# A change to a kernel

A Trainium2 kernel in raw Bass. Each change is traced through the code before it is run; then its result is given, and at the end why.

## The inputs

The reference program's inputs, by name, type and shape:

~~~text
x: float32 [2, 512, 128]
ctx_1024: float32 [2, 154, 128]
mask_BxS2_bk0: bool [2, 154]
mask_BxS_ik0: int32 [2, 512]
L0_xattn_Wq: float32 [32, 128]
L0_xattn_bq: float32 [32]
L0_xattn_Wk: float32 [32, 128]
L0_xattn_bk: float32 [32]
L0_xattn_Wo: float32 [128, 1024]
L0_xattn_bo: float32 [128]
L0_ffn_ln1_w: float32 [128]
L0_ffn_ln1_b: float32 [128]
L0_ffn_ln2_w: float32 [128]
L0_ffn_ln2_b: float32 [128]
L0_ffn_conv_w: float32 [128, 1, 3]
L0_ffn_attn_w: float32 [128, 384]
L0_ffn_proj_w: float32 [128, 128]
L0_ffn_router_w: float32 [128, 4]
L0_ffn_expert_wv: float32 [4, 128, 1024]
L0_ffn_expert_proj: float32 [4, 512, 128]
L1_xattn_Wq: float32 [128, 1024]
L1_xattn_Wkv: float32 [128, 2048]
L1_xattn_Wout: float32 [1024, 128]
L1_xattn_bout: float32 [128]
L1_ffn_Win: float32 [128, 64]
L1_ffn_bin_: float32 [64]
L1_ffn_W1: float32 [64, 16]
L1_ffn_b1: float32 [64, 16]
L1_ffn_W2: float32 [64, 16]
L1_ffn_b2: float32 [64]
L1_ffn_Wout: float32 [64, 128]
L1_ffn_bout: float32 [128]
~~~

## The kernel

This version passes the check below. Parts that the changes do not touch are left out, as marked.

~~~python
from contextlib import ExitStack
import numpy as np
import concourse.bass as bass
from concourse import mybir
F32 = mybir.dt.float32
BF16 = mybir.dt.bfloat16
I32 = mybir.dt.int32
U8 = mybir.dt.uint8
ALU = mybir.AluOpType
ACT = mybir.ActivationFunctionType
AX = mybir.AxisListType
P = 128
B, T, D = 2, 512, 128
QT = T // P
NT = B * QT
KEYS = 154
# ... lines 17 to 19 left out
HB, HDB = 16, 8
HC, HDC = 16, 64
GH = 8
BANK_HEADS = ((0, 3), (3, 6), (6, 8))
UW = GH * KEYS
# ... lines 25 to 30 stand in the diff
M1 = 64
ROWS = 96
SPLIT = 9 * HDB
# ... lines 34 to 40 stand in the diff
    def __call__(self, ins):
        ins.then_inc(self.sem, 1)
        self.n += 1
    def wait(self):
        self.eng.wait_ge(self.sem, self.n)
class Carve:
    def __init__(self, tensor):
        self.t, self.at = tensor, 0
    def f32(self, cols, rows=P):
        a = self.t[0:rows, self.at:self.at + cols]
        self.at += cols
        return a
    def bf16(self, cols, rows=P):
        return self.f32(cols // 2, rows).bitcast(BF16)
def program(nc, t_in, out):
    ctx = ExitStack()
    with ctx:
        def sb(name, shape, dt=F32):
            return ctx.enter_context(nc.sbuf_tensor(name, shape, dt))
        def sem(name):
            return ctx.enter_context(nc.semaphore(name))
        X = sb("X", [P, NT, D])
        U = sb("U", [P, NT, D])
        XN = sb("XN", [P, NT, D])
        XT = sb("XT", [P, B, T])
        HT = sb("HT", [P, B, T + 2])
        HC2 = sb("HC2", [P, B, T])
        vec = sb("vec", [P, V_N])
        rowv = sb("rowv", [P, R_N, D])
        cst = sb("cst", [P, 3, P])
# ... lines 71 to 74 left out
        onesb = sb("onesb", [P, P], BF16)
# ... lines 76 to 86 left out
        mB = sb("mB", [P, B, HB, QT])
        nmf = sb("nmf", [HB * QT, 3, P])
        nm3 = sb("nm3", [HB * QT, B, 3, P], BF16)
# ... lines 90 to 96 stand in the diff
        WW = sb("WW", [P, GH, D])
        win2 = sb("win2", [P, P])
        cbias = sb("cbias", [P, D])
# ... lines 100 to 118 left out
        BIGW = 22000
# ... lines 120 to 146 left out
        at = c.at
# ... lines 148 to 151 left out
        c.at = at
        PTb = c.f32(8 * T).rearrange("p (n q) -> p n q", n=8)
        assert c.at <= BIGW, c.at
        c = Carve(big)
        wv = c.f32(E * 2 * FF).rearrange("p (e n) -> p e n", e=E)
# ... lines 157 to 164 stand in the diff
        RJ = c.f32(GH * B * T).rearrange("p (j t) -> p j t", j=GH)
        inner = c.f32(2 * B * T).rearrange("p (r t) -> p r t", r=2)
# ... lines 167 to 172 stand in the diff
        F_LN = 26
        F_LATE = 32
# ... lines 175 to 186 left out
        PREC = list(prec_jobs())
# ... lines 188 to 195 left out
        zeroed = sem("zeroed")
        zeroedB = sem("zeroedB")
        zeroedC = sem("zeroedC")
        LNS = ("a", "u", "b", "m", "c", "d")
# ... lines 200 to 203 left out
        ln_T = {n: sem(f"ln_T_{n}") for n in LNS if n != "u"}
        preA_mm, preA_act, ktA_ready = sem("preA_mm"), sem("preA_act"), sem("ktA_ready")
        bqA_ready, bias8_mm = sem("bqA_ready"), sem("bias8_mm")
        kzA_ready, part8_ready, brow_ready, consts_ready = sem("kzA_ready"), sem("part8_ready"), sem("brow_ready"), sem("consts_ready")
# ... lines 208 to 226 left out
        m_ready = [sem(f"m_ready{b}") for b in range(B)]
        st_mm, st_exp, av_step, yg_ready = sem("st_mm"), sem("st_exp"), sem("av_step"), sem("yg_ready")
# ... lines 229 to 236 stand in the diff
            "s_in_mm", "s_in_ready", "relu_ready", "ffn_mm", "ffn_added"))
        stored = sem("stored")
        own_dve = sem("own_dve")
# ... lines 240 to 246 stand in the diff
        PART_PIECES = ((0, 1), (3, 4), (2,))
        LAST = 2
# ... lines 249 to 254 left out
        M_TURN = 32 + 2
        M_MERGE = 32+10
# ... lines 257 to 265 stand in the diff
            if m < M_MERGE:
                return [((0, 1), 2 * (m % 3), s_mm, s_max, m + 1)]
# ... lines 268 to 271 left out
        ident = cst[:, 0, :]
# ... lines 273 to 275 left out
        def _(sp):
# ... lines 277 to 280 left out
            sp.wait_ge(zeroed, 1)
            sp.dma_start(wqA[0:HA * HDA], i["A_Wq"]).then_inc(ld_wq, 16)
            sp.dma_start(cst[:], i["consts"]).then_inc(ld_cst, 16)
            sp.dma_start(mask_words, i["mask_keys"].to_broadcast([HA, B * KEYS // 4])).then_inc(ld_mask, 16)
            sp.dma_start(rowv[:], i["rows"].unsqueeze(0).to_broadcast([P, R_N, D])).then_inc(ld_rows, 16)
            sp.dma_start(maskx[:], i["mask_x"]).then_inc(ld_rows, 16)
            sp.wait_ge(zeroed, Z_EARLY)
# ... lines 288 to 294 left out
            sp.wait_ge(zeroed, Z_WOUT)
            for j in range(2):
                sp.dma_start(woutZ[64 * j:64 * j + 64, :, j, :],
                             i["C_Wout"].rearrange("(c j e) o -> j e c o", j=2, e=HDC)[j]).then_inc(ld_c, 16)
            sp.dma_start(aqkv[:], i["B_qkv"].rearrange("p (s n) -> p s n", s=5)).then_inc(ld_b, 16)
# ... lines 300 to 305 stand in the diff
            for b in range(B):
# ... lines 307 to 310 left out
                for a in range(3):
                    sp.dma_start(ks[b][24 * a:24 * a + 24, :, :],
                                 scr_qk[b, 1].rearrange("a (d h) t -> (a d) h t", h=HB)).then_inc(stack_ready[b], 16)
                    for j in range(3):
                        r = 24 * a + 8 * j
                        sp.dma_start(qs[b][r:r + 8, :, :],
                                     scr_qk[b, 0, a].rearrange("(d h) t -> d h t", h=HB)).then_inc(stack_ready[b], 16)
            for b in range(B):
# ... lines 319 to 322 left out
                sp.dma_start(qs[b][SPLIT:SPLIT + 3, :, :],
                             scr_m[b].rearrange("a (h t) -> a h t", h=HB)).then_inc(m_ready[b], 16)
# ... lines 325 to 330 stand in the diff
            sp.wait_ge(stored, 16 * len(PIECES))
        @block.gpsimd
        def _(pool):
            pool.memset(wqA, 0.0).then_inc(zeroed, 1)
            pool.memset(ctxT[:, :, KEYS:KPAD], 0.0).then_inc(zeroed, 1)
            pool.memset(KzA, 0.0).then_inc(zeroed, 1)
            pool.memset(minus_half[:], -0.5).then_inc(zeroed, 1)
            pool.memset(onesb[:], 1.0).then_inc(zeroed, 1)
            pool.memset(browb, 0.0).then_inc(zeroed, 1)
            for r in range(2):
                pool.memset(PN[r][:, GH * P:BLK * P], 0.0).then_inc(zeroed, 1)
            pool.wait_ge(zeroed, Z_EARLY)
            def ln_rsqrt(name, seqs=range(B), tiles=None):
                for b in seqs:
                    pool.wait_ge(ln_var[name], b + 1)
                    s = slice(*(tiles or (b * QT, b * QT + QT)))
                    pool.tensor_tensor(rstd[:, s], ve[:, s], minus_half[:, s], ALU.pow).then_inc(ln_rstd[name], 1)
            def unit_norms(st, between={}):
                for u in range(UNITS[st]):
                    if u in between:
                        between[u]()
                    pool.wait_ge(unit_rec[st], u + 1)
                    if u >= 2:
                        pool.wait_ge(unit_turned[st], u - 1)
                    r = urec[:, u % 3, :].unsqueeze(2)
                    pn = PN[u % 2]
                    pool.tensor_tensor(pn[:, 0:GH * P].rearrange("p (h k) -> p h k", h=GH),
                                       Pt[u % 3][:, :, 0:KM], r.to_broadcast([P, GH, KM]), ALU.mult).then_inc(unit_norm[st], 1)
                    pool.tensor_tensor(pn[:, GH * P:BLK * P].rearrange("p (h k) -> p h k", h=GH)[:, :, 0:KR],
# ... lines 360 to 365 stand in the diff
            unit_norms("A", {NT - 1: lambda: ln_rsqrt("u", (0,))})
            ln_rsqrt("b", (0,))
            ln_rsqrt("u", (1,))
# ... lines 369 to 395 left out
            pool.wait_ge(zeroedB, 6)
# ... lines 397 to 414 stand in the diff
        def _(dve):
            own = Own(dve, own_dve)
            tile = lambda n: slice(n, n + 1)
            def ln_stats(name, src, b, ready, tiles=None):
                ready()
                lo, hi = tiles or (b * QT, b * QT + QT)
                for n in range(lo, hi):
                    own(dve.bn_stats(stats[:, n, :], src[:, n, :]))
                own.wait()
                for n in range(lo, hi):
                    own(dve.bn_aggr(mv[:, n, :], stats[:, n, :]))
                own.wait()
                s = slice(lo, hi)
                dve.tensor_scalar(ve[:, s], mv[:, s, 1], EPS, None, ALU.add).then_inc(ln_var[name], 1)
            def ln_apply(name, src, dst, b, tiles=None):
                dve.wait_ge(ln_rstd[name], b + 1)
                for n in range(*(tiles or (b * QT, b * QT + QT))):
                    dve.tensor_scalar(dst[:, n, :], src[:, n, :], mv[:, n, 0:1], rstd[:, tile(n)],
                                      ALU.subtract, ALU.mult).then_inc(ln_norm[name], 1)
# ... lines 434 to 477 left out
            def keys_by_head(b):
                dve.tensor_tensor(KzA[0:HA * HDA, b], KTA[:, b:b + 1, :].to_broadcast([32, HA, KEYS]),
                                  vec[0:32, V_HM:V_HM + HA].unsqueeze(2).to_broadcast([32, HA, KEYS]),
                                  ALU.mult).then_inc(kzA_ready, 1)
# ... lines 482 to 484 left out
            own.wait()
            dve.wait_ge(bias8_mm, 1)
            own(dve.scalar_tensor_tensor(bias8, PS[0:HA, 1, 0:B * KEYS], 0.5, mrow, ALU.mult, ALU.add))
            own.wait()
            parts = part8.rearrange("p a b k -> p a (b k)")
            own(dve.tensor_copy(parts[:, 0], bias8))
            own.wait()
            own(dve.tensor_tensor(rest8, bias8, parts[:, 0], ALU.subtract))
            own.wait()
            own(dve.tensor_copy(parts[:, 1], rest8))
            own.wait()
            dve.tensor_tensor(parts[:, 2], rest8, parts[:, 1], ALU.subtract).then_inc(part8_ready, 1)
            def x_plus(b, row):
                s = slice(QT * b, QT * b + QT)
                own(dve.tensor_tensor(X[:, s, :], X[:, s, :], row.unsqueeze(1).to_broadcast([P, QT, D]), ALU.add))
                own.wait()
            def constants():
# ... lines 502 to 507 stand in the diff
                own(dve.tensor_scalar(rowbias[:], rowbias[:], -1.0, 1.0, ALU.mult, ALU.add))
                own.wait()
                own(dve.tensor_scalar(rowbias[:], rowbias[:], -MASK_NEG, None, ALU.mult))
            ln_apply("a", X, XN, 0)
# ... lines 512 to 514 left out
            def ln_u_stats(b):
                ln_stats("u", X, b, lambda: dve.wait_ge(tile_added["A"], QT * b + QT))
            def ln_b_stats(b):
                ln_apply("u", X, U, b)
                ln_stats("b", U, b, lambda: dve.wait_ge(ln_norm["u"], QT * b + QT))
            def convolve(b):
                dve.wait_ge(ln_T["b"], b + 1)
                dve.wait_ge(zeroed, Z_ALL)
# ... lines 523 to 525 left out
                own.wait()
                own(dve.scalar_tensor_tensor(o, h[:, 1:T + 1], vec[:, V_CONV + 1:V_CONV + 2], o, ALU.mult, ALU.add))
                own.wait()
# ... lines 529 to 587 left out
            def normalise_outputs(b):
                for qt in range(QT):
# ... lines 590 to 596 left out
                    dve.tensor_tensor(yn[:, qt].rearrange("p (h d) -> p h d", h=HB), yv[:, :, 0:HDB],
                                      rB[:, n % 2, :].unsqueeze(2).to_broadcast([P, HB, HDB]), ALU.mult).then_inc(y_norm, 1)
            def add_attention(b):
                dve.wait_ge(proj_mm, b + 1)
                s = slice(QT * b, QT * b + QT)
                dve.tensor_tensor(U[:, s, :], PS[:, 5, :].rearrange("p (t d) -> p t d", t=QT), U[:, s, :],
                                  ALU.add).then_inc(attn_added, 1)
            def x_plus_u(b):
                s = slice(QT * b, QT * b + QT)
                own(dve.tensor_tensor(X[:, s, :], X[:, s, :], U[:, s, :], ALU.add))
                own.wait()
            def route(b):
# ... lines 609 to 611 left out
                dve.tensor_copy(lg[:, 0, s], L).then_inc(routed, 1)
                dve.wait_ge(routed, b + 1)
                own(dve.tensor_reduce(mx[:, 0, s], lg[:, 0, s], AX.X, ALU.max))
                own.wait()
                own(dve.tensor_tensor(lg[:, 1, s], lg[:, 0, s], mx[:, 0, s].unsqueeze(2).to_broadcast([P, QT, E]), ALU.is_equal))
                own.wait()
                own(dve.tensor_tensor(lg[:, 2, s], lg[:, 1, s],
                                      rowv[:, R_RANK, 0:QT * E].rearrange("p (n e) -> p n e", e=E), ALU.mult))
# ... lines 620 to 627 stand in the diff
                    dve.tensor_scalar(WW[:, j, :], wout2[:], vec[:, V_W2 + j:V_W2 + j + 1], None, ALU.mult).then_inc(ww_ready, 1)
                dve.tensor_scalar(b2r[:], ones[0:M1, :], vec[0:M1, V_B2:V_B2 + 1], None, ALU.mult).then_inc(b2_ready, 1)
                dve.wait_ge(cb_mm, 1)
                dve.tensor_tensor(cbias[:], PS[:, LN_BANK, 0:D], rowv[:, R_BOUT2, :], ALU.add).then_inc(cb_ready, 1)
            def ln_m(b):
                ln_stats("m", U, b, lambda: dve.wait_ge(attn_added, b + 1))
# ... lines 634 to 654 stand in the diff
            for m in range(M_TURN, M_MERGE):
# ... lines 656 to 665 left out
            add_attention(0)
            ln_m(0)
# ... lines 668 to 698 stand in the diff
                x_plus(1, rowv[:, R_BOUT1, :])
            def ln_d_first():
                ln_apply("d", X, XN, 0)
                dve.wait_ge(ln_norm["d"], QT)
# ... lines 703 to 712 stand in the diff
                def part(i):
                    i.then_inc(inner_ready, 1)
                c = slice(PARTS[b][0] * P, PARTS[b][1] * P)
# ... lines 716 to 728 left out
            def add_last(b):
                for k in PART_PIECES[b]:
                    (lo, hi), bank = PIECES[k]
                    dve.wait_ge(ffn_mm, k + 1)
                    dve.tensor_tensor(X[:, lo:hi, :], PS[:, bank, 0:(hi - lo) * D].rearrange("p (t d) -> p t d", d=D),
                                      X[:, lo:hi, :], ALU.add).then_inc(ffn_added, 1)
            add_tile("C", NT - 2)
# ... lines 736 to 739 left out
            add_tile("C", NT - 1)
# ... lines 741 to 751 left out
        def _(act):
            def copy(dst, src, scale=1.0):
                return act.activation(dst, src, ACT.Copy, scale=scale)
            def ln_out(name, dst, w=None, bias=None, seqs=range(B)):
                for b in seqs:
# ... lines 757 to 759 left out
                    else:
                        act.activation(dst[:, b, :], PS[:, LN_BANK, :], ACT.Identity,
                                       scale=w, bias=bias).then_inc(ln_T[name], 1)
# ... lines 763 to 774 left out
            def copy_A(m0, m1):
                for m in range(m0, m1):
                    kind, b, k = PREA[m]
# ... lines 778 to 786 left out
            def copy_C(n0, n1):
                for n in range(n0, n1):
                    kind, i, _ = PREC[n]
# ... lines 790 to 805 left out
                    elif kind == "vr":
                        g, b = i
                        copy(vwCr[:, b, g, :], PS[:, bank, 0:D]).then_inc(preC_act, 1)
                    else:
                        copy(XN[:, QT * i:QT * i + QT, :].rearrange("p t d -> p (t d)"), PS[:, bank, :]).then_inc(preC_act, 1)
            x_t = t_in["x"].rearrange("b (t p) d -> p b t d", p=P)
            for b in range(B):
                act.dma_start(X[:, QT * b:QT * b + QT, :], x_t[:, b]).then_inc(ld_x[b], 16)
# ... lines 814 to 823 left out
            ln_out("b", HT[:, :, 2:T + 2], *ln1, seqs=(1,))
            copy_C(F_LN, len(PREC))
            act.wait_ge(scr_written[B - 1], 16)
            def turn_outputs(b):
# ... lines 828 to 833 stand in the diff
                act.wait_ge(st_mm, n + 1)
# ... lines 835 to 837 left out
                act.activation(PTb[:, slot:slot + 2, 0:w], PS[:, 2 * pair:2 * pair + 2, 0:w], ACT.Exp,
                               scale=float(HDB) ** -0.5).then_inc(st_exp, 1)
                if n == 2 * S_TAIL + 1:
# ... lines 841 to 855 stand in the diff
                copy(XT[:].rearrange("p b t -> p (b t)")[:, lo * P:hi * P], PS[:, LN_BANK, 0:(hi - lo) * P]).then_inc(ln_T["d"], 1)
            def inner_input(b):
                lo, hi = PARTS[b]
                act.wait_ge(s_in_mm, b + 1)
                act.activation(sT[:, lo * P:hi * P], PS[:, S_BANK[b], 0:(hi - lo) * P], ACT.Identity,
                               bias=vec[:, V_BIN:V_BIN + 1]).then_inc(s_in_ready, 1)
                act.wait_ge(s_in_ready, b + 1)
            def inner_units(b, js):
                c = slice(PARTS[b][0] * P, PARTS[b][1] * P)
                for j in js:
                    act.activation(RJ[:, j, c], sT[:, c], ACT.Relu, scale=vec[:, V_W1 + j:V_W1 + j + 1],
                                   bias=vec[:, V_B1 + j:V_B1 + j + 1]).then_inc(relu_ready, 1)
# ... lines 868 to 881 left out
        def _(pe):
            def mm(o, lhsT, rhs, start=True, stop=True):
                return pe.matmul(o, lhsT, rhs, start=start, stop=stop)
# ... lines 885 to 892 left out
            def units(st, kk, vwm, vwr, between={}):
                n_u, per = UNITS[st], PER[st]
                for u in range(n_u + 3):
                    if u < n_u:
# ... lines 897 to 900 left out
                        for k, (h0, h1) in enumerate(BANK_HEADS):
                            w = (h1 - h0) * KEYS
                            at = hg * UW + h0 * KEYS
# ... lines 904 to 927 left out
                    if 2 <= u <= n_u + 1:
# ... lines 929 to 931 left out
                            pe.wait_ge(unit_PT[st], v)
# ... lines 933 to 939 stand in the diff
                        i.then_inc(unit_turned[st], 1)
                    if u in between:
                        between[u]()
            def fold_A(m0, m1):
                for m in range(m0, m1):
                    kind, b, k = PREA[m]
# ... lines 946 to 962 left out
            def fold_C(n0, n1):
# ... lines 964 to 966 left out
                for n in range(n0, n1):
                    kind, i, _ = PREC[n]
# ... lines 969 to 1025 left out
            def queries_keys(b):
# ... lines 1027 to 1031 left out
                for s in range(4):
                    mm(PS[:, 3 + s, :], aqkv[:, s, :], HC2[:, b, :]).then_inc(qkv_mm, 1)
# ... lines 1034 to 1036 left out
            turn("b", XN, (1,))
            fold_C(F_LN, F_QKV[1])
            queries_keys(1)
# ... lines 1040 to 1046 stand in the diff
                    pe.wait_ge(m_split, b)
                pe.transpose(PS[0:HB * QT, 6, 0:P], mB[:, b].rearrange("p h t -> p (h t)"), ident).then_inc(m_turned, 1)
            def scores_for_maximum(m):
                b, n = divmod(m, 32)
# ... lines 1051 to 1110 left out
            def turn_normalised(b):
                pe.wait_ge(y_norm, QT * b + QT)
                if b:
                    pe.wait_ge(cb_ready, 1)
# ... lines 1115 to 1122 left out
            def logits(b):
                pe.wait_ge(ln_T["m"], b + 1)
                for t in range(QT):
# ... lines 1126 to 1131 stand in the diff
                    for pair in range(2):
                        outputs(s - 1, pair)
# ... lines 1134 to 1159 left out
                elif s == S_LN:
                    turn("m", XN, (0,))
                elif s == S_LN + 1:
# ... lines 1163 to 1210 stand in the diff
                if b:
                    pe.wait_ge(ln_T["d"], b)
# ... lines 1213 to 1216 left out
            def inner_input(b):
                lo, hi = PARTS[b]
                pe.wait_ge(ln_T["d"], b + 1)
                if b == 1:
                    pe.wait_ge(unit_shift["C"], 6 * NT)
                mm(PS[:, S_BANK[b], 0:(hi - lo) * P], win2[:],
                   XT[:].rearrange("p b t -> p (b t)")[:, lo * P:hi * P]).then_inc(s_in_mm, 1)
            def last_outputs(b):
                pe.wait_ge(inner_ready, (GH + 1) * (b + 1))
                for k in PART_PIECES[b]:
                    (lo, hi), bank = PIECES[k]
                    for t in range(lo, hi):
                        i = mm(PS[:, bank, (t - lo) * P:(t - lo) * P + P], inner[:, 0, t * P:t * P + P], wout2[:])
                    i.then_inc(ffn_mm, 1)
            def second_input():
# ... lines 1232 to 1238 stand in the diff
            inner_input(2)
            last_outputs(0)
# ... lines 1241 to 1259 left out
def _layout(a):
# ... lines 1261 to 1272 left out
    vec[0:32, V_BQ], vec[0:32, V_BK] = a["L0_xattn_bq"], a["L0_xattn_bk"]
    vec[0:32, V_HM:V_HM + HA] = np.repeat(np.eye(HA, dtype=f32), HDA, 0)
# ... lines 1275 to 1280 stand in the diff
    q, k, v = w[:, 0:D], w[:, D:2 * D], w[:, 2 * D:3 * D]
    qkv = np.concatenate([q[:, by_dim.ravel()], q[:, turned.ravel()], k[:, by_dim.ravel()], k[:, turned.ravel()], v], 1)
# ... lines 1283 to 1304 left out
~~~

## The check

Each version is built for the chip and then run in the instruction-level simulator with its race detector on. The run must end, and the outputs must be finite and agree with the reference within bounds. A version can fail by a data race, a semaphore race, a deadlock, NaN or inf, wrong values, a read of memory that it has not written, or a refusal by the build. The simulator fills memory that was never written with NaN and refuses most reads of bytes that still belong to an earlier tile.

## Change 1, to the kernel above

~~~diff
--- before.py
+++ after.py
@@ -25,6 +25,8 @@
 BLK = GH + GH // 4
 E, FF = 4, 512
 FC = FF // P
+SLOTS = QT + E - 1
+NS = B * SLOTS
 NEG = -1.0e30
 EPS = 1.0e-5
 MASK_NEG = 1.0e6
@@ -34,7 +36,8 @@
 (V_LN1W, V_LN1B, V_LN2W, V_LN2B, V_CONV, V_W1, V_B1, V_W2, V_BIN, V_B2, V_BQ, V_BK, V_HM) = (
     0, 1, 2, 3, 4, 7, 15, 23, 31, 32, 33, 34, 35)
 V_N = 43
-R_BO, R_BOUT1, R_BOUT2, R_RANK, R_N = 0, 1, 2, 3, 4
+R_BO, R_BOUT1, R_BOUT2, R_RANK, R_SUMS, R_N = 0, 1, 2, 3, 4, 5
+C_OVER, C_SLOT = 32, 64
 class Own:
     def __init__(self, eng, sem):
         self.eng, self.sem, self.n = eng, sem, 0
@@ -90,7 +93,18 @@
         rB = sb("rB", [P, 2, HB])
         lg = sb("lg", [P, 4, NT, E])
         mx = sb("mx", [P, 2, NT])
-        onehot = sb("onehot", [P, NT, E])
+        chosen = sb("chosen", [P, B, QT + 1, E], BF16)
+        beforeb = sb("beforeb", [P, P], BF16)
+        over = sb("over", [P, E, QT])
+        sums = sb("sums", [P, 2 * E, E * QT])
+        place = sb("place", [P, 2 * E])
+        rank = sb("rank", [P, 2, QT, E])
+        posf = sb("posf", [P, QT])
+        pos = sb("pos", [P, B, QT], I32)
+        past = sb("past", [P, SLOTS, E - 1])
+        slot_ef = sb("slot_ef", [P, SLOTS])
+        slot_e = sb("slot_e", [P, B, SLOTS], I32)
+        zrow = sb("zrow", [P, D])
         rw = sb("rw", [P, E])
         b2r = sb("b2r", [M1, P])
         wout2 = sb("wout2", [P, D])
@@ -157,8 +171,15 @@
         c.at = HB * T - E * FC * D
         pj = c.f32(E * FC * D).rearrange("p (e f d) -> p e f d", e=E, f=FC)
         c.at = HB * T
-        sg = c.f32(2 * T).rearrange("p (r t) -> p r t", r=2)
-        G = c.f32(2 * FC * T).rearrange("p (r f t) -> p r f t", r=2, f=FC)
+        sg = c.f32(2 * FF).rearrange("p (r f) -> p r f", r=2)
+        G = c.f32(2 * FF).rearrange("p (r f) -> p r f", r=2)
+        GT = c.f32(2 * FC * P).rearrange("p (r f t) -> p r f t", r=2, f=FC)
+        YS = c.f32(B * SLOTS * D).rearrange("p (b s d) -> p b s d", b=B, s=SLOTS)
+        assert c.at <= 2 * HB * T
+        c.at = 2 * HB * T + 8 * T
+        XS = c.f32(SLOTS * D).rearrange("p (s d) -> p s d", s=SLOTS)
+        assert c.at <= BIGW, c.at
+        XST = [HC2[:].rearrange("p b t -> p (b t)"), HT[:].rearrange("p b t -> p (b t)")]
         c = Carve(big)
         c.at = 3 * UW + 4 * BLK * P
         sT = c.f32(B * T)
@@ -167,6 +188,8 @@
         assert c.at <= BIGW, c.at
         PS = ctx.enter_context(nc.psum_tensor("PS", [P, 8, 512], F32))
         scr_qk = nc.dram_tensor("scr_qk", (B, 2, 3, P, T), BF16, kind="Internal").ap()
+        scr_x = [nc.dram_tensor(f"scr_x{b}", (SLOTS * P, D), F32, kind="Internal").ap() for b in range(B)]
+        scr_y = [nc.dram_tensor(f"scr_y{b}", (SLOTS * P, D), F32, kind="Internal").ap() for b in range(B)]
         scr_m = nc.dram_tensor("scr_m", (B, 3, HB * QT * P), BF16, kind="Internal").ap()
         F_UNIT = (3, 6, 9)
         F_QKV = (14,30)
@@ -229,8 +252,15 @@
         y_turned, y_norm, yT_mm, yT_ready, proj_mm, attn_added = (sem(n) for n in (
             "y_turned", "y_norm", "yT_mm", "yT_ready", "proj_mm", "attn_added"))
         logit_mm, routed = sem("logit_mm"), sem("routed")
-        gv_mm, gate_ready, g_ready, moe_mm, moe_added = (sem(n) for n in (
-            "gv_mm", "gate_ready", "g_ready", "moe_mm", "moe_added"))
+        chosen_ready, rank_mm, placed = sem("chosen_ready"), sem("rank_mm"), sem("placed")
+        slots_zeroed = sem("slots_zeroed")
+        scattered = [sem(f"scattered{b}") for b in range(B)]
+        slots_loaded = [sem(f"slots_loaded{b}") for b in range(B)]
+        slots_stored = [sem(f"slots_stored{b}") for b in range(B)]
+        gathered = [sem(f"gathered{b}") for b in range(B)]
+        slot_turned, slot_T = sem("slot_turned"), sem("slot_T")
+        hid_mm, gate_ready, g_ready, g_turned, gT_ready, moe_mm, y_ready, moe_added = (sem(n) for n in (
+            "hid_mm", "gate_ready", "g_ready", "g_turned", "gT_ready", "moe_mm", "y_ready", "moe_added"))
         cb_mm, cb_ready, b2_ready, inner_ready, ww_ready = (sem(n) for n in (
             "cb_mm", "cb_ready", "b2_ready", "inner_ready", "ww_ready"))
         s_in_mm, s_in_ready, relu_ready, ffn_mm, ffn_added = (sem(n) for n in (
@@ -240,7 +270,8 @@
         UNITS = {"A": NT, "C": 2 * NT}
         PER = {"A": 1, "C": 2}
         LN_BANK = 7
-        Z_EARLY, Z_WOUT, Z_ALL = 8, 9, 12
+        R_AT, R_COLS = 64, (QT + 1) * E
+        Z_EARLY, Z_WOUT, Z_SLOT, Z_ALL = 8, 9, 11, 14
         PARTS = ((0, QT), (QT, NT - 1), (NT - 1, NT))
         S_BANK = (7, 1, 0)
         PIECES = (((0, 2), 2), ((2, 4), 3), ((7, 8), 6), ((4, 6), 4), ((6, 7), 5))
@@ -257,9 +288,10 @@
         S_MAX = (64 - M_MERGE) // 2
         S_TAIL = 17
         S_LN = 21
-        K_LNM = 5
-        K_LNC = 5 * FC + 6
-        U_LNC, U_LND = 5, 2 * QT + 6
+        S_RANK, S_SLOT = 24, 29
+        SLOT_PARTS = ((0, QT), (QT, SLOTS))
+        N_YT, N_PROJ, N_LNM, N_LOGIT, N_RANK, N_LNC = 0, 1, 2, 3, 5, SLOTS + 4
+        U_LNC, U_LND = 7, 2 * QT + 6
         PREA = ([("kk", 0, k) for k in range(3)] + [("vw", 0, k) for k in range(2)] + [("kk", 1, k) for k in range(3)]
                 + [("vr", 0, 0)] + [("vw", 1, k) for k in range(2)] + [("vr", 1, 0)])
         def max_parts(m):
@@ -300,6 +332,10 @@
             sp.dma_start(cossin[:], i["cossin"]).then_inc(ld_b, 16)
             sp.dma_start(projw[:], i["B_proj"]).then_inc(ld_b, 16)
             sp.dma_start(rw[:], i["router"]).then_inc(ld_b, 16)
+            sp.wait_ge(zeroed, Z_SLOT)
+            for b in range(B):
+                sp.dma_start(scr_x[b].rearrange("(s p) d -> p s d", p=P),
+                             zrow[:].unsqueeze(1).to_broadcast([P, SLOTS, D])).then_inc(slots_zeroed, 16)
             for j in range(2):
                 sp.dma_start(win2[:, 64 * j:64 * j + 64], i["D_Win"]).then_inc(ld_d, 16)
                 sp.dma_start(wout2[64 * j:64 * j + 64, :], i["D_Wout"]).then_inc(ld_d, 16)
@@ -325,6 +361,14 @@
             sp.wait_ge(st_mm, 32)
             sp.dma_start(wv, i["wv"].rearrange("e p n -> p e n")).then_inc(ld_moe, 16)
             sp.dma_start(pj, i["pj"].rearrange("e (f p) d -> p e f d", p=P)).then_inc(ld_moe, 16)
+            for b in range(B):
+                sp.wait_ge(scattered[b], 16 * QT)
+                if b:
+                    sp.wait_ge(slot_turned, len(SLOT_PARTS) * b)
+                sp.dma_start(XS, scr_x[b].rearrange("(s p) d -> p s d", p=P)).then_inc(slots_loaded[b], 16)
+            for b in range(B):
+                sp.wait_ge(y_ready, SLOTS * (b + 1))
+                sp.dma_start(scr_y[b].rearrange("(s p) d -> p s d", p=P), YS[:, b]).then_inc(slots_stored[b], 16)
             for k, ((lo, hi), _) in enumerate(PIECES):
                 sp.wait_ge(ffn_added, k + 1)
                 sp.dma_start(out.rearrange("b (t p) d -> p (b t) d", p=P)[:, lo:hi, :], X[:, lo:hi, :]).then_inc(stored, 16)
@@ -360,6 +404,8 @@
                                        Pt[u % 3][:, :, KM:KEYS], r.to_broadcast([P, GH, KR]), ALU.mult).then_inc(unit_norm[st], 1)
             ln_rsqrt("a")
             pool.memset(woutZ, 0.0).then_inc(zeroed, 1)
+            pool.memset(zrow[:], 0.0).then_inc(zeroed, 1)
+            pool.memset(chosen[:], 0.0).then_inc(zeroed, 1)
             pool.memset(ones[:], 1.0).then_inc(zeroed, 1)
             pool.memset(HT[:, :, 0:2], 0.0).then_inc(zeroed, 1)
             pool.memset(kz, 0.0).then_inc(zeroed, 1)
@@ -397,18 +443,33 @@
             for b in range(B):
                 pool.tensor_copy(vaug[:, b, :, :, 0:HDB],
                                  XN[:, QT * b:QT * b + QT, :].rearrange("p t (h d) -> p t h d", h=HB)).then_inc(v_ready, 1)
-            ln_rsqrt("m")
+            def scatter(b):
+                pool.wait_ge(placed, b + 1)
+                pool.wait_ge(slots_zeroed, 16 * B)
+                for t in range(QT):
+                    pool.indirect_dma_start(scr_x[b], bass.IndirectOffsetOnAxis(ap=pos[:, b, t:t + 1], axis=0),
+                                            XN[:, QT * b + t, :], None).then_inc(scattered[b], 16)
+            def gather(b):
+                pool.wait_ge(slots_stored[b], 16)
+                for t in range(QT):
+                    pool.indirect_dma_start(XN[:, QT * b + t, :], None, scr_y[b],
+                                            bass.IndirectOffsetOnAxis(ap=pos[:, b, t:t + 1], axis=0)).then_inc(gathered[b], 16)
+            ln_rsqrt("m", (0,))
+            scatter(0)
+            ln_rsqrt("m", (1,))
+            scatter(1)
+            gather(0)
             ln_rsqrt("c", (0,))
             pool.wait_ge(ln_rstd["c"], 1)
-            pool.wait_ge(gv_mm, E * B * FC)
+            pool.wait_ge(hid_mm, NS)
             pool.memset(PN[0][:, GH * P:BLK * P], 0.0).then_inc(zeroedC, 1)
             def second_blocks():
                 pool.wait_ge(unit_norm["C"], 2)
-                pool.wait_ge(moe_mm, E * B)
+                pool.wait_ge(moe_mm, NS)
                 pool.memset(PN[1][:, GH * P:BLK * P], 0.0).then_inc(zeroedC, 1)
                 pool.wait_ge(zeroedC, 2)
             pool.wait_ge(zeroedC, 1)
-            unit_norms("C", {1: second_blocks, 2: lambda: ln_rsqrt("c", (1,)), 2 * QT + 3: lambda: ln_rsqrt("d", (0,))})
+            unit_norms("C", {1: second_blocks, 3: lambda: gather(1), 5: lambda: ln_rsqrt("c", (1,)), 2 * QT + 3: lambda: ln_rsqrt("d", (0,))})
             for part in range(1, len(PARTS)):
                 ln_rsqrt("d", (part,), PARTS[part])
         @block.vector
@@ -502,6 +563,7 @@
                 dve.wait_ge(ld_rows, 32)
                 for b in range(B):
                     x_plus(b, rowv[:, R_BO, :])
+                dve.tensor_scalar(beforeb[:], cst[:, 1, :], 0.0, None, ALU.is_lt).then_inc(consts_ready, 1)
                 dve.tensor_copy(cstb[:], cst[:]).then_inc(consts_ready, 1)
                 own(dve.tensor_copy(rowbias[:], maskx[:]))
                 own.wait()
@@ -620,8 +682,31 @@
                 own.wait()
                 own(dve.tensor_reduce(mx[:, 1, s], lg[:, 2, s], AX.X, ALU.max))
                 own.wait()
-                own(dve.tensor_tensor(onehot[:, s], lg[:, 2, s], mx[:, 1, s].unsqueeze(2).to_broadcast([P, QT, E]), ALU.is_equal))
-                own.wait()
+                dve.wait_ge(zeroed, Z_ALL)
+                dve.tensor_tensor(chosen[:, b, 0:QT], lg[:, 2, s], mx[:, 1, s].unsqueeze(2).to_broadcast([P, QT, E]),
+                                  ALU.is_equal).then_inc(chosen_ready, 1)
+            def place_rows(b):
+                dve.wait_ge(rank_mm, b + 1)
+                R = PS[:, 6, R_AT + b * R_COLS:R_AT + (b + 1) * R_COLS].rearrange("p (t e) -> p t e", e=E)
+                rows = rowv[:, R_RANK, C_OVER:C_OVER + E * QT].rearrange("p (e k) -> p e k", e=E)
+                own(dve.tensor_tensor(over[:], R[:, QT, :].unsqueeze(2).to_broadcast([P, E, QT]), rows, ALU.is_gt))
+                own.wait()
+                own(dve.tensor_tensor(sums[:], over[:].rearrange("p e k -> p (e k)").unsqueeze(1).to_broadcast([P, 2 * E, E * QT]),
+                                      rowv[:, R_SUMS, :].rearrange("p (r n) -> p r n", r=2 * E), ALU.mult))
+                own.wait()
+                own(dve.tensor_reduce(place[:], sums[:], AX.X, ALU.add))
+                own.wait()
+                own(dve.tensor_tensor(rank[:, 0], R[:, 0:QT, :], place[:, 0:E].unsqueeze(1).to_broadcast([P, QT, E]), ALU.add))
+                own(dve.tensor_tensor(past[:], place[:, E:2 * E - 1].unsqueeze(1).to_broadcast([P, SLOTS, E - 1]),
+                                      rowv[:, R_RANK, C_SLOT:C_SLOT + SLOTS * (E - 1)].rearrange("p (s e) -> p s e", e=E - 1), ALU.is_le))
+                own.wait()
+                own(dve.tensor_tensor(rank[:, 1], rank[:, 0], chosen[:, b, 0:QT], ALU.mult))
+                own(dve.tensor_reduce(slot_ef[:], past[:], AX.X, ALU.add))
+                own.wait()
+                own(dve.tensor_reduce(posf[:], rank[:, 1], AX.X, ALU.add))
+                own(dve.tensor_copy(slot_e[:, b], slot_ef[:]))
+                own.wait()
+                dve.tensor_copy(pos[:, b], posf[:]).then_inc(placed, 1)
             def fold_last():
                 dve.wait_ge(ld_d, 64)
                 for j in range(GH):
@@ -634,21 +719,19 @@
                 x_plus_u(b)
                 dve.wait_ge(v_ready, B)
                 ln_apply("m", U, XN, b)
-            def expert_gates(k):
-                n, f = divmod(k, FC)
-                if n >= 2 and f == 0:
-                    dve.wait_ge(moe_mm, n - 1)
-                dve.wait_ge(gate_ready, k + 1)
-                dve.tensor_tensor(G[:, n % 2, f, :], sg[:, k % 2, :], PS[:, 2 * (k % 2) + 1, :], ALU.mult).then_inc(g_ready, 1)
-            def add_expert(n):
-                b, e = divmod(n, E)
+            def gates(n):
+                dve.wait_ge(gate_ready, n + 1)
+                if n >= 2:
+                    dve.wait_ge(g_turned, n - 1)
+                dve.tensor_tensor(G[:, n % 2], sg[:, n % 2], PS[:, 2 * (n % 2) + 1, :], ALU.mult).then_inc(g_ready, 1)
+            def keep_slot(n):
+                b, i = divmod(n, SLOTS)
                 dve.wait_ge(moe_mm, n + 1)
-                if e:
-                    dve.wait_ge(moe_added, QT * n)
-                for t in range(QT):
-                    i = QT * b + t
-                    dve.scalar_tensor_tensor(X[:, i, :], PS[:, 4 + n % 2, t * P:t * P + P], onehot[:, i, e:e + 1],
-                                             X[:, i, :], ALU.mult, ALU.add).then_inc(moe_added, 1)
+                dve.tensor_copy(YS[:, b, i], PS[:, 5, 0:D]).then_inc(y_ready, 1)
+            def add_experts(b):
+                dve.wait_ge(gathered[b], 16 * QT)
+                s = slice(QT * b, QT * b + QT)
+                dve.tensor_tensor(X[:, s, :], X[:, s, :], XN[:, s, :], ALU.add).then_inc(moe_added, 1)
             for m in range(M_TURN):
                 maximum(m)
             split_maxima(0)
@@ -668,31 +751,31 @@
             copy_outputs(1, (0,))
             fold_last()
             route(0)
+            place_rows(0)
             copy_outputs(1, (1, 2, 3))
             normalise_outputs(1)
-            for k in range(2):
-                expert_gates(k)
-            add_attention(1)
-            for k in range(2, E * B * FC):
-                n, f = divmod(k, FC)
-                expert_gates(k)
-                if f == FC - 1 and 1 <= n < E * B - 1:
-                    add_expert(n - 1)
-                if k == 2:
+            for n in range(NS):
+                gates(n)
+                if n >= 2:
+                    keep_slot(n - 2)
+                if n == N_PROJ:
+                    add_attention(1)
                     ln_stats("m", U, 1, lambda: dve.wait_ge(attn_added, 2))
-                elif k == 3:
                     x_plus_u(1)
                     ln_apply("m", U, XN, 1)
-                elif k == FC + 3:
+                elif n == N_LOGIT:
                     route(1)
-                elif k == 5 * FC:
-                    ln_stats("c", X, 0, lambda: dve.wait_ge(moe_added, QT * E))
-                elif k == 5 * FC + 3:
+                elif n == N_RANK:
+                    place_rows(1)
+                elif n == N_LNC:
+                    add_experts(0)
+                    ln_stats("c", X, 0, lambda: dve.wait_ge(moe_added, 1))
                     ln_apply("c", X, XN, 0)
                     dve.wait_ge(ln_norm["c"], QT)
                     x_plus(0, rowv[:, R_BOUT1, :])
             def ln_c_stats():
-                ln_stats("c", X, 1, lambda: dve.wait_ge(moe_added, QT * E * B))
+                add_experts(1)
+                ln_stats("c", X, 1, lambda: dve.wait_ge(moe_added, B))
             def ln_c_second():
                 ln_apply("c", X, XN, 1)
                 dve.wait_ge(ln_norm["c"], NT)
@@ -703,10 +786,10 @@
                 dve.wait_ge(cb_ready, 1)
                 x_plus(0, cbias[:])
             units("C", lambda u: rowbias[:, tile(u // 2)], {
-                0: lambda: add_expert(E * B - 2),
-                1: lambda: add_expert(E * B - 1),
-                2: ln_c_stats,
-                3: ln_c_second,
+                0: lambda: keep_slot(NS - 2),
+                1: lambda: keep_slot(NS - 1),
+                4: ln_c_stats,
+                5: ln_c_second,
                 2 * QT + 3: lambda: ln_stats("d", X, 0, lambda: dve.wait_ge(tile_added["C"], QT)),
                 2 * QT + 5: ln_d_first})
             def sum_inner(b, js):
@@ -828,6 +911,16 @@
                 act.wait_ge(yT_mm, b + 1)
                 copy(yT[:].rearrange("p t q -> p (t q)"), PS[:, LN_BANK, :]).then_inc(yT_ready, 1)
             ln2 = (vec[:, V_LN2W:V_LN2W + 1], vec[:, V_LN2B:V_LN2B + 1])
+            def slots_out(b, part):
+                lo, hi = SLOT_PARTS[part]
+                act.wait_ge(slot_turned, len(SLOT_PARTS) * b + part + 1)
+                act.activation(XST[b][:, lo * P:hi * P], PS[:, LN_BANK, 0:(hi - lo) * P], ACT.Identity,
+                               scale=ln2[0], bias=ln2[1]).then_inc(slot_T, 1)
+            def copy_gates(n):
+                act.wait_ge(g_turned, n + 1)
+                if n >= 2:
+                    act.wait_ge(moe_mm, n - 1)
+                copy(GT[:, n % 2].rearrange("p f t -> p (f t)"), PS[:, 4, :]).then_inc(gT_ready, 1)
             for n in range(B * 4 * QT * 2):
                 s, pair = divmod(n, 2)
                 w = T - P * (s % QT)
@@ -841,15 +934,26 @@
                     turn_outputs(0)
                 if n == 2 * S_LN + 1:
                     ln_out("m", XT, *ln2, seqs=(0,))
-            for k in range(E * B * FC):
-                act.wait_ge(gv_mm, k + 1)
-                act.activation(sg[:, k % 2, :], PS[:, 2 * (k % 2), :], ACT.Silu).then_inc(gate_ready, 1)
-                if k == 1:
+                for part in range(len(SLOT_PARTS)):
+                    if n == 2 * (S_SLOT + part) + 1:
+                        slots_out(0, part)
+            for n in range(NS):
+                act.wait_ge(hid_mm, n + 1)
+                if n >= 2:
+                    act.wait_ge(g_ready, n - 1)
+                act.activation(sg[:, n % 2], PS[:, 2 * (n % 2), :], ACT.Silu).then_inc(gate_ready, 1)
+                if n >= 1:
+                    copy_gates(n - 1)
+                if n == N_YT:
                     turn_outputs(1)
-                elif k == K_LNM:
+                elif n == N_LNM:
                     ln_out("m", XT, *ln2, seqs=(1,))
-                elif k == K_LNC:
+                elif n == SLOTS - 1:
+                    for part in range(len(SLOT_PARTS)):
+                        slots_out(1, part)
+                elif n == N_LNC + 1:
                     ln_out("c", XT, seqs=(0,))
+            copy_gates(NS - 1)
             def ln_d_out(b):
                 lo, hi = PARTS[b]
                 act.wait_ge(ln_turned["d"], b + 1)
@@ -933,7 +1037,8 @@
                         elif st == "A":
                             pe.wait_ge(preA_act, len(PREA))
                         else:
-                            pe.wait_ge(moe_added, E * NT)
+                            pe.wait_ge(gT_ready, NS)
+                            pe.wait_ge(y_ready, NS)
                         for k in range(BLK):
                             i = pe.transpose(PS[:, 3 + k // 4, (k % 4) * P:(k % 4) * P + P],
                                              PN[v % 2][:, k * P:k * P + P], ident)
@@ -1040,7 +1145,7 @@
             fold_C(F_QKV[1], F_LATE)
             pe.wait_ge(preC_act, sum(j[2] for j in PREC[:F_LATE]))
             pe.wait_ge(qk_ready, B)
-            pe.wait_ge(consts_ready, 1)
+            pe.wait_ge(consts_ready, 2)
             def turn_maxima(b):
                 pe.wait_ge(*((s1_max, 2 * (64 - M_MERGE)) if b else (s_max, 32)))
                 if b:
@@ -1126,6 +1231,30 @@
                     n = QT * b + t
                     i = mm(PS[:, 6, n * E:n * E + E], XT[:, b, t * P:t * P + P], rw[:])
                 i.then_inc(logit_mm, 1)
+            def rank_rows(b):
+                pe.wait_ge(chosen_ready, b + 1)
+                R = PS[:, 6, R_AT + b * R_COLS:R_AT + (b + 1) * R_COLS].rearrange("p (t e) -> p t e", e=E)
+                mm(R, beforeb[:], chosen[:, b], stop=False)
+                for t in range(QT):
+                    i = mm(R[:, t + 1:, :], onesb[:], chosen[:, b, t:t + 1, :].to_broadcast([P, QT - t, E]),
+                           start=False, stop=t == QT - 1)
+                i.then_inc(rank_mm, 1)
+            def turn_slots(b, part):
+                lo, hi = SLOT_PARTS[part]
+                if part == 0:
+                    pe.wait_ge(slots_loaded[b], 16)
+                    pe.wait_ge(cb_ready, 1)
+                    pe.wait_ge(ln_T["m"], b + 1)
+                else:
+                    pe.wait_ge(slot_T, len(SLOT_PARTS) * b + part)
+                for t in range(lo, hi):
+                    i = pe.transpose(PS[:, LN_BANK, (t - lo) * P:(t - lo) * P + P], XS[:, t, :], ident)
+                i.then_inc(slot_turned, 1)
+            slot_of = []
+            def load_slots(b):
+                pe.wait_ge(placed, b + 1)
+                for t in range(SLOTS):
+                    slot_of.append(pe.value_load(slot_e[0:1, b, t:t + 1], min_val=0, max_val=E - 1))
             for s in range(2 * 16):
                 b, step = divmod(s, 16)
                 if s == 16:
@@ -1163,48 +1292,72 @@
                     logits(0)
                     pe.wait_ge(b2_ready, 1)
                     mm(PS[:, LN_BANK, 0:D], b2r[:], wout2[0:M1, :]).then_inc(cb_mm, 1)
+                elif s == S_RANK:
+                    rank_rows(0)
+                for part in range(len(SLOT_PARTS)):
+                    if s == S_SLOT + part:
+                        turn_slots(0, part)
             for pair in range(2):
                 outputs(31, pair)
             turn_outputs(1, range(QT - 1))
-            def hidden(k):
-                n, f = divmod(k, FC)
-                b, e = divmod(n, E)
-                if k == 0:
+            wv_flat = wv.rearrange("p e n -> p (e n)")
+            pj_flat = pj.rearrange("p e f d -> p (e f d)")
+            def hidden(n):
+                b, i = divmod(n, SLOTS)
+                if n == 0:
                     pe.wait_ge(ld_moe, 32)
-                if k >= 2:
-                    pe.wait_ge(g_ready, k - 1)
-                if k == E * FC:
-                    pe.wait_ge(ln_T["m"], B)
-                mm(PS[:, 2 * (k % 2), :], wv[:, e, f * P:f * P + P], XT[:, b, :])
-                mm(PS[:, 2 * (k % 2) + 1, :], wv[:, e, FF + f * P:FF + f * P + P], XT[:, b, :]).then_inc(gv_mm, 1)
+                if i == 0:
+                    pe.wait_ge(slot_T, len(SLOT_PARTS) * (b + 1))
+                if n >= 2:
+                    pe.wait_ge(g_ready, n - 1)
+                x = XST[b][:, i * P:i * P + P]
+                mm(PS[:, 2 * (n % 2), :], x, wv_flat[:, bass.ds(slot_of[n] * (2 * FF), FF)])
+                mm(PS[:, 2 * (n % 2) + 1, :], x, wv_flat[:, bass.ds(slot_of[n] * (2 * FF) + FF, FF)]).then_inc(hid_mm, 1)
+            def turn_gates(n):
+                pe.wait_ge(g_ready, n + 1)
+                if n >= 1:
+                    pe.wait_ge(gT_ready, n)
+                for f in range(FC):
+                    i = pe.transpose(PS[:, 4, f * P:f * P + P], G[:, n % 2, f * P:f * P + P], ident)
+                i.then_inc(g_turned, 1)
             def project(n):
-                pe.wait_ge(g_ready, FC * n + FC)
+                pe.wait_ge(gT_ready, n + 1)
+                if n >= 1:
+                    pe.wait_ge(y_ready, n)
+                else:
+                    pe.wait_ge(attn_added, B)
+                for f in range(FC):
+                    i = mm(PS[:, 5, 0:D], GT[:, n % 2, f, :], pj_flat[:, bass.ds(slot_of[n] * (FC * D) + f * D, D)],
+                           start=f == 0, stop=f == FC - 1)
+                i.then_inc(moe_mm, 1)
+            load_slots(0)
+            for n in range(NS):
+                hidden(n)
+                if n >= 1:
+                    turn_gates(n - 1)
                 if n >= 2:
-                    pe.wait_ge(moe_added, QT * (n - 1))
-                if n == 1:
-                    pe.wait_ge(attn_added, B)
-                for t in range(QT):
-                    for f in range(FC):
-                        i = mm(PS[:, 4 + n % 2, t * P:t * P + P], G[:, n % 2, f, t * P:t * P + P],
-                               pj[:, n % E, f, :], start=f == 0, stop=f == FC - 1)
-                i.then_inc(moe_mm, 1)
-            for k in range(E * B * FC):
-                hidden(k)
-                n, f = divmod(k, FC)
-                if k == 1:
+                    project(n - 2)
+                if n == N_YT:
                     turn_outputs(1, (QT - 1,))
                     turn_normalised(1)
-                elif k == 2:
+                elif n == N_PROJ:
                     project_outputs(1)
-                elif k == K_LNM:
+                elif n == N_LNM:
                     turn("m", XN, (1,))
-                elif k == K_LNM + 2:
+                elif n == N_LOGIT:
                     logits(1)
-                elif k == K_LNC:
+                elif n == N_RANK:
+                    rank_rows(1)
+                elif n == SLOTS - 1:
+                    for part in range(len(SLOT_PARTS)):
+                        turn_slots(1, part)
+                    load_slots(1)
+                elif n == N_LNC + 1:
                     turn("c", XN, (0,))
-                if f == 1 and 1 <= n < E * B - 1:
-                    project(n - 1)
-            pe.wait_ge(g_ready, E * B * FC)
+            pe.wait_ge(g_ready, NS)
+            def last_gates():
+                turn_gates(NS - 1)
+                project(NS - 2)
             def turn_d(b):
                 lo, hi = PARTS[b]
                 pe.wait_ge(ln_norm["d"], hi)
@@ -1232,7 +1385,7 @@
                 turn_d(1)
                 inner_input(1)
             units("C", kkC, vwCm, vwCr, {
-                0: lambda: project(E * B - 2), 1: lambda: project(E * B - 1),
+                0: last_gates, 1: lambda: project(NS - 1),
                 U_LNC: lambda: turn("c", XN, (1,)), U_LND: lambda: turn_d(0),
                 2 * NT - 1: lambda: inner_input(0), 2 * NT + 1: second_input})
             turn_d(2)
@@ -1275,6 +1428,10 @@
     rows = np.zeros((R_N, D), f32)
     rows[R_BO], rows[R_BOUT1], rows[R_BOUT2] = a["L0_xattn_bo"], a["L1_xattn_bout"], a["L1_ffn_bout"]
     rows[R_RANK, 0:NT * E] = np.tile(np.arange(E, 0, -1), NT)
+    rows[R_RANK, C_OVER:C_OVER + E * QT] = np.tile(P * np.arange(QT), E)
+    rows[R_RANK, C_SLOT:C_SLOT + SLOTS * (E - 1)] = np.repeat(np.arange(SLOTS), E - 1)
+    e = np.arange(E)
+    rows[R_SUMS] = np.concatenate([np.repeat(P * (e[None, :] < e[:, None]), QT, 1), np.repeat(e[None, :] <= e[:, None], QT, 1)]).ravel()
     w = a["L0_ffn_attn_w"]
     by_dim = np.arange(HB * HDB).reshape(HB, HDB).T
     turned = np.roll(by_dim, -(HDB // 2), axis=0)
~~~

### Trace

1. The diff, in order.
- Constants: `SLOTS`=7, `NS`=14, a fifth `rowv` row, `C_OVER`=32, `C_SLOT`=64.
- `onehot` goes; `chosen`, `beforeb`, `over`, `sums`, `place`, `rank`, `pos`, `slot_e`, `zrow` and others arrive.
- `big`: `sg`, `G`, `GT`, `YS`, `XS`; `XST` reuses HC2 and HT.
- DRAM `scr_x`, `scr_y`; new semaphores; Z counts 8/9/11/14.
- SP zeroes `scr_x`, loads `XS`, stores `YS`.
- Pool: two memsets, scatter, gather, moved `ln_rsqrt` calls.
- DVE: `beforeb`, `place_rows`, `gates`, `keep_slot`, `add_experts`.
- ACT: `slots_out`, `copy_gates`.
- PE: `rank_rows`, `turn_slots`, `load_slots`, new `hidden`, `turn_gates`, `project`; unit hooks move.
- `_layout`: table rows.

2. Do the zero counts match? Eight early, woutZ 9, zrow 10, chosen 11, ones 12, HT 13, kz 14. SP waits 11 before reading `zrow`; DVE waits 14 before writing `chosen`. The zero row `chosen[:, b, QT]` is therefore written before PE reads it through `chosen_ready`. Both `slots_zeroed` increments are awaited as 32.

3. Space in `big`, in columns: sg 8192..9216, G ..10240, GT ..11264, YS (2·7·128=1792) ..13056; the bound is 16384. XS is 20480..21376, below 22000. The old sg and G ran to 13312. New small tensors add about 2.4 KB per partition; the total cannot be formed. `XST` needs 896 columns; HC2 has 1024 and HT 1028.

4. Rank arithmetic. `mm(R, beforeb, chosen)` writes 5·4=20 columns, then t=0 adds onto `R[:,1:]` (16 columns), t=3 onto `R[:,4:]` (4). Row QT thus holds totals. Does the opening start harm the logits in bank 6? The PSUM page of the Trainium skill says it clears bits, not data, and no other PE write falls inside the group. R occupies columns 64..103. `beforeb` depends on `cst[:,1]`, whose filling is left out; either strict triangle gives unique ranks.

5. Placement. `over` compares totals with 0,128,256,384, so a count of 128 gives one block. Sums rows 0..3 give 128·(blocks before e), rows 4..7 cumulative blocks. Worst case is seven blocks, matching SLOTS. `slot_e` counts three boundaries, so it lies in 0..3. 2E·E·QT = 128 fills the row; C_SLOT ends at 85. Every dependent DVE pair has `own.wait()`; `slot_e` is waited before the `placed` instruction issues, so `placed` covers it. Each instruction has at most one PSUM input.

6. Scatter and loads. Each scatter adds 16, awaited at 64; positions are unique across the four tiles, so no row repeats. Zeroing is ordered by `slots_zeroed`. XN[b] is finished because turn, logits, route and rank precede `placed`. XS for b=1 waits `slot_turned` 2, both turns of b=0. Unfilled rows read zeros, then get the LN bias: finite.

7. Could PE's `rank_rows(0)` at s=24 block for ever? It needs DVE `route(0)`, after `copy_outputs(1,(0,))` and `fold_last`, whose cb_mm is issued with logits(0) before s=24. `place_rows(0)` then needs only rank_mm. At s=29 `turn_slots(0,0)` needs the load, which follows Pool's scatter and SP past `st_mm` 32. ACT at n=59 runs its exp, then `slots_out(0,0)`; PE at s=30 waits slot_T 1. No cycle on these lines.

8. Bank 7. Does `turn_normalised(1)` overwrite what `slots_out(0,1)` reads? `hidden(0)` waits slot_T 2 earlier on PE, closing it. `turn_slots(1,0)` waits ln_T["m"] 2, part 1 waits slot_T 3, and turn c at n=12 follows `hidden(7)`, which waits slot_T 4.

9. Pipeline, first trips. n=0: hidden uses banks 0,1. n=1: turn_gates(0) waits g_ready 1; bank 4's earlier users are behind y_norm in `turn_normalised(1)`. n=2: project(0) in bank 5 waits attn_added 2, after DVE read bank 5. Middle n=6: hidden waits g_ready 5, turn_gates(5) waits gT_ready 5, project(4) waits y_ready 4; DVE supplies keep_slot(3) at n=5. `gates(n)` waits g_turned n-1 before G is reused; sg is guarded by g_ready n-1; GT by moe_mm n-1.

10. Last trips. The loop ends with project(11). PE hook 0 does turn_gates(13), project(12), needing y_ready 12 from DVE n=13. ACT's trailing copy_gates(13) supplies gT_ready 14. Hook 1's project(13) waits y_ready 13 from DVE hook 0. Pool's `second_blocks` waits moe_mm 14, which hook 1 reaches without unit 1's normalised result.

11. Overlays in units C. PN[0] meets wv at 3696..4096, guarded by hid_mm 14. PN[1]'s tail 6000..6256 meets pj at 6144, guarded by moe_mm 14. PT reaches 8816 over sg; PE waits gT_ready 14 and y_ready 14 before the first turn. RJ 9840..18032 covers YS; Pool waits both stores before its gathers, and DVE's gathered waits precede the later LN d chain.

12. Gather deadlock? gather(0) needs y_ready 7, from DVE n=8; DVE asks at n=11. SP passed the b=1 load after placed 2 at DVE n=5. gather(1) sits before Pool's unit 3; the store needs y_ready 14 from DVE hook 1. DVE asks at hook 4.

13. Tightest point: Pool runs `ln_rsqrt("c",(1,))` before unit 5, hence after norm of unit 4, while DVE hook 5 waits for it. Unit 4's reciprocal must come by DVE step 5, and unit_turned 3 by PE step 4. The DVE units loop is left out; a lag of one unit passes, two would hang. The old pairing (Pool 2, DVE 3) allowed more slack. Nothing printed shows a lag of two. PE's turn moved to 7, before unit 8 needs sequence 1; ACT's matching hook is left out.

14. Dynamic operands: `slot_of[n]*1024+512` plus 512 reaches 4096 at most; pj reaches 3·512+384+128=2048. Registers are loaded after `placed`; 14 values are loaded on PE, seven per sequence, and the Trainium skill does not say how many fit. PE waits consts_ready 2, covering both `beforeb` and `cstb`. SBUF-to-DRAM indirect copies are issued from GpSimd, the engine the DMA page of the Trainium skill gives for indirect patterns.

15. Weighing: no printed line breaks order, values or bounds. The riskiest new access is project(0) into bank 5, closed by `pe.wait_ge(attn_added, B)`; the residual risks are the shortened slack in step 13 and the live registers. The forecast is that the run ends with correct outputs.

Verdict before the run: it passes the check (chance of passing: 75 in 100).

### Result

The version passed the check.

## Why change 1 passed

A near version failed with a data race:

~~~text
PsumBankConflict: PSUM bank conflict (core 0): Activation READ(PS) and the earlier PE WRITE(PS) both use PSUM bank 2, partitions 0-31, and nothing orders them: the earlier instruction is PE instruction #1214 and engine Activation is only synchronized with PE instructions through #1203.
Prior Instruction I-4457 :  PE Matmult out=[dt.float32@PS_set+1024:[[4096, 128], [1, 308]]] in=[dt.float32@kkC_set+924:[[4928, 128], [1, 308]], dt.float32@XT_set:[[1024, 128], [1, 128]]] start_tensor_calc=True stop_tensor_calc=True tile_size=(128, 128) tile_position=(0, 0)  update:S[scores_mm_C]++1
[cut]
~~~

From that version to this one:

~~~diff
--- before.py
+++ after.py
@@ -1355,4 +1355,5 @@
                 elif n == N_LNC + 1:
                     turn("c", XN, (0,))
+            pe.wait_ge(g_ready, NS)
             def last_gates():
                 turn_gates(NS - 1)
~~~

The break was closest at the hand-over of PSUM banks from the expert loop to `units("C", ...)`. `hidden(13)` writes banks 2 and 3. ACT's Silu reads `PS[:, 2 * (n % 2), :]`, bank 2, and DVE's `gates(13)` reads bank 3. Inside the loop, PE's last `g_ready` wait is `turn_gates(12)`'s, for 13, which releases banks 0 and 1 only. The next `g_ready` wait, for 14 in `last_gates`, is called after unit 0's scores have been issued.

`pe.wait_ge(g_ready, NS)` stands before them. `gates(13)` increments `g_ready` to 14 and itself waits `gate_ready` 14, so both readers have finished.

The near version lacks just that line. Its message names a PE Matmult of 308 columns, `kkC_set` against `XT_set`, at offset 1024. That is bank 2 with the two heads of `BANK_HEADS[2]`. The Activation read, not named further, is likely the Silu of n=13. The checker finds nothing ordering the two.

The PSUM page of the Trainium skill gives the rule: two engines may not access one bank and quadrant together. The old kernel had `pe.wait_ge(g_ready, E * B * FC)` there.

The trace in hindsight. No single step decided it: steps 2 to 12 close orders and bounds one by one, but none follows banks 0 to 2 from `hidden` into the C scores. Step 10 walks the last trips and step 11 the overlays without the wait `g_ready` 14. Step 15 names project(0) in bank 5 as riskiest, which `attn_added` does close.

Step 3 is false in "about 2.4 KB": the additions make 2312 bytes per partition, 2184 net of `onehot`.

Step 13 rested on the left-out DVE units loop, step 9's bank 4 claim and step 8's `turn_normalised(1)` on left-out lines. The pass settles for the simulator the slack in step 13, and for this check that the registers in step 14 fit; on a chip both are not run.

To carry over. When a software-pipelined loop is rewritten, take its last trips' PSUM banks and find, before the next phase's first matmul into each, the wait that covers every ACT and DVE reader. A wait placed inside a later hook may come after that matmul.
